# A change to a kernel

A Trainium2 kernel in raw Bass. Each change is traced through the code before it is run; then its result is given, and at the end why.

## The inputs

From the reference program:

~~~python
kernel_name = 'mk_adj_resnorm_d2_adj_r2_35a902'
_drawn_inputs = setup_inputs
def setup_inputs(seed: int=0):
    np.random.seed(seed)
    _w = jnp.asarray
    def _rec_inputs():
        import jax
        import jax.numpy as jnp
        _gk = jax.random.key(seed)
        x = 7.22e-05 + 1 * jax.random.normal(jax.random.fold_in(_gk, 1), (4096, 256), jnp.float32)
        _w = (1.0 + jnp.arange(4096, dtype=jnp.float32)) ** (-0.5)
        _w = _w / _w.mean()
        _pij = jnp.clip(0.00390625 * _w[:, None] * _w[None, :], 0.0, 1.0)
        _a = jax.random.uniform(jax.random.fold_in(_gk, 2), (4096, 4096)) < _pij
        _a = jnp.logical_or(_a, jnp.eye(4096, dtype=bool))
        _af = _a.astype(jnp.float32)
        _af = _af * jax.random.uniform(jax.random.fold_in(_gk, 3), (4096, 4096), jnp.float32, 0.05, 1)
        adj = _af
        return (x, adj)
    x, adj = _rec_inputs()
    def _L0_gnn_setup():
        import jax, jax.numpy as jnp
        import numpy as np
        N = 8192
        F_IN = 256
        F_OUT = 256
        key = jax.random.key(seed)
        k = jax.random.split(key, 6)
        h = jax.random.normal(k[0], (N, F_IN), dtype=jnp.float32)
        adj = jax.random.uniform(k[1], (N, N), dtype=jnp.float32)
        W_neigh = jax.random.normal(k[2], (F_OUT, F_IN), dtype=jnp.float32) * (1.0 / np.sqrt(F_IN))
        b_neigh = jax.random.normal(k[3], (F_OUT,), dtype=jnp.float32) * 0.01
        W_self = jax.random.normal(k[4], (F_OUT, F_IN), dtype=jnp.float32) * (1.0 / np.sqrt(F_IN))
        b_self = jax.random.normal(k[5], (F_OUT,), dtype=jnp.float32) * 0.01
        return {'h': h, 'adj': adj, 'W_neigh': W_neigh, 'b_neigh': b_neigh, 'W_self': W_self, 'b_self': b_self}
    _L0_gnn_all = _L0_gnn_setup()
    _L0_gnn_in = {k: v for k, v in _L0_gnn_all.items() if k in ('W_neigh', 'b_neigh', 'W_self', 'b_self')}
    del _L0_gnn_all
    def _L1_gnn_setup():
        import jax, jax.numpy as jnp
        import numpy as np
        N = 4096
        DIN = 256
        DOUT = 256
        key = jax.random.key(seed)
        k1, k2, k3 = jax.random.split(key, 3)
        x = jax.random.normal(k1, (N, DIN), dtype=jnp.float32)
        adj = jax.random.uniform(k2, (N, N), dtype=jnp.float32)
        W = jax.random.normal(k3, (DIN, DOUT), dtype=jnp.float32) * (1.0 / np.sqrt(DIN))
        b = jnp.zeros((DOUT,), dtype=jnp.float32)
        return {'x': x, 'adj': adj, 'W': W, 'b': b}
    _L1_gnn_all = _L1_gnn_setup()
    _L1_gnn_in = {k: v for k, v in _L1_gnn_all.items() if k in ('W', 'b')}
    del _L1_gnn_all
    return {'x': x, 'adj': adj, 'L0_gnn_W_neigh': _L0_gnn_in['W_neigh'], 'L0_gnn_b_neigh': _L0_gnn_in['b_neigh'], 'L0_gnn_W_self': _L0_gnn_in['W_self'], 'L0_gnn_b_self': _L0_gnn_in['b_self'], 'L1_gnn_W': _L1_gnn_in['W'], 'L1_gnn_b': _L1_gnn_in['b']}
def setup_inputs(seed=0):
    import zlib
    import numpy as np
    out = dict(_drawn_inputs(seed))
    spreads = {'L1_gnn_b': (0.0, 0.1)}
    factors = {'L0_gnn_b_neigh': 8.0, 'L0_gnn_b_self': 8.0}
    for name, (base, spread) in spreads.items():
        noise = np.random.default_rng([zlib.crc32(name.encode()), seed]).standard_normal(out[name].shape)
        drawn = base * np.exp(spread * noise) if base else spread * noise
        out[name] = jnp.asarray(drawn.astype(out[name].dtype))
    for name, factor in factors.items():
        out[name] = (out[name] * factor).astype(out[name].dtype)
    return out
~~~

## The kernel

This version passes the check below. Lines that stand in the diff are not repeated here, as marked.

~~~python
import numpy as np
import concourse.bass as bass
from concourse import mybir
from contextlib import ExitStack
N = 4096
F = 256
P = 128
FH = F // P
JT = N // P
IB = 512
NB = N // IB
TB = IB // P
UJ = 2
NU = JT // UJ
UW = UJ * IB
RING = 4
XC = 4
NXC = JT // XC
ZOWN = JT - TB
EPS_DEG = 1e-5
EPS_NORM = 1e-5
TINY = 1e-35
def build(nc, x_nat, xt_in, adj_in, wn_in, bn_in, ws_in, bs_in, w1_in, b1_in, out):
    f32 = mybir.dt.float32
    f32r = mybir.dt.float32r
    ALU = mybir.AluOpType
    ACT = mybir.ActivationFunctionType
    ctx = ExitStack()
    with ctx:
        def sb(name, shape, dt=f32):
            return ctx.enter_context(nc.sbuf_tensor(name, shape, dt))
        def sem(name):
            return ctx.enter_context(nc.semaphore(name))
        x1_dram = nc.dram_tensor("x1_scratch", [NB, TB, P, F], f32, kind="Internal").ap()
        xs = sb("xs", [P, JT, 2, F], f32r)
        zs = sb("zs", [P, ZOWN, 2, F], f32r)
        raw = sb("raw", [P, RING, UW])
        hi = sb("hi", [P, RING, UW], f32r)
        lo = sb("lo", [P, RING, UW], f32r)
        acc = sb("acc", [P, 2, UW])
        st_hi = sb("st_hi", [P, FH, IB], f32r)
# ... lines 42 to 48 stand in the diff
        bias0 = sb("bias0", [P, F])
        bias1 = sb("bias1", [P, F])
        bias_s = sb("bias_s", [P, F])
        ones = sb("ones", [P, 1])
        free_mark = sb("free_mark", [P, 1])
        root_in = sb("root_in", [P, 2 * TB])
        root = sb("root", [P, 2 * TB])
        inv_root = sb("inv_root", [P, 2 * TB])
        newton = sb("newton", [P, 2 * TB])
        rs = root_in[:, TB:2 * TB]
        rstd = inv_root[:, 0:TB]
        pos = sb("pos", [P, TB])
        rdeg = sb("rdeg", [P, TB])
        d_all = sb("d_all", [P, JT])
        d_cur = sb("d_cur", [P, TB])
        stats = sb("stats", [P, TB, 6])
        mv = sb("mv", [P, TB, 2])
        nmr = sb("nmr", [P, TB])
# ... lines 67 to 94 stand in the diff
            return zs[:, bass.ds(e * TB + t, 1)]
        def moving_weight(layer, part, k):
            if layer == 0:
                return wn[:, part, k, :]
            return (w1_lo if part else w1_hi)[:, k, :]
        def stationary(layer, part, jt, f):
            if layer == 0:
                return xs[:, jt, part, f * P:(f + 1) * P]
            src = zs[:, jt] if jt < ZOWN else xs[:, jt - ZOWN]
            return src[:, part, f * P:(f + 1) * P]
        def layers(eng, one_block, last_epilogue):
            for layer in range(2):
                one_block(layer, 0, 0, None if layer == 0 else (0, NB - 1))
                with eng.Fori(1, NB - 1, 2) as b:
                    one_block(layer, b, 1, (layer, b - 1))
                    one_block(layer, b + 1, 0, (layer, b))
                one_block(layer, NB - 1, 1, (layer, NB - 2))
            last_epilogue((1, NB - 1))
        @block.sync
        def _(sp):
            def load_x(c):
                if c >= 2:
# ... lines 117 to 158 stand in the diff
            pool.memset(ones[:, :], 1.0).then_inc(ones_set, 1)
# ... lines 160 to 176 stand in the diff
                                       scale=rstd[:, t:t + 1]).then_inc(x1_ready, 1)
                    act.wait_ge(x1_ready, (n + 1) * TB)
                    if layer == 0:
# ... lines 180 to 320 stand in the diff
                            dve.tensor_copy(a, raw[:, slot(u), :]).then_inc(acc_done, 1)
# ... lines 322 to 396 stand in the diff
    from concourse.bass_utils import run_bass_kernel_spmd
    as_np = np.asarray
    x, adj = as_np(x), as_np(adj)
    def contraction_rows(w):
        return np.ascontiguousarray(w.reshape(FH, P, F).transpose(1, 0, 2))
    arrays = {
        "x_nat": np.ascontiguousarray(x.reshape(NB, TB, P, F).transpose(0, 2, 1, 3)),
        "xt": np.ascontiguousarray(x.T.reshape(FH, P, NB, IB).transpose(2, 1, 0, 3)),
        "adj_t": np.ascontiguousarray(adj.T.reshape(NU, UJ, P, NB, IB).transpose(3, 0, 2, 1, 4))
                   .reshape(NB, NU, P, UW),
        "wn": contraction_rows(as_np(L0_gnn_W_neigh).T),
        "bn": as_np(L0_gnn_b_neigh),
        "ws": contraction_rows(as_np(L0_gnn_W_self).T),
        "bs": as_np(L0_gnn_b_self),
        "w1": contraction_rows(as_np(L1_gnn_W)),
        "b1": as_np(L1_gnn_b),
    }
    nc = bacc.Bacc("TRN2", target_bir_lowering=False, num_devices=1)
    args = [nc.dram_tensor(name, a.shape, mybir.dt.from_np(a.dtype), kind="ExternalInput").ap()
            for name, a in arrays.items()]
    out = nc.dram_tensor("out", (NB, TB, P, F), mybir.dt.float32, kind="ExternalOutput").ap()
    build(nc, *args, out)
    r = run_bass_kernel_spmd(nc, [arrays], core_ids=[0])
    return r.results[0]["out"].reshape(N, F)
~~~

## The check

Each version is built for the chip and then run in the instruction-level simulator with its race detector on. The run must end, and the outputs must be finite and agree with the reference within bounds. A version can fail by a data race, a semaphore race, a deadlock, NaN or inf, wrong values, a read of memory that it has not written, or a refusal by the build. The simulator fills memory that was never written with NaN and refuses most reads of bytes that still belong to an earlier tile.

## Change 1, to the kernel above

~~~diff
--- before.py
+++ after.py
@@ -42,7 +42,7 @@
         st_lo = sb("st_lo", [P, FH, IB], f32r)
         xt = sb("xt_sb", [P, FH, IB])
         wn = sb("wn_sb", [P, 2, FH, F], f32r)
-        ws = sb("ws_sb", [P, FH, F])
+        ws = sb("ws_sb", [P, 2, FH, F], f32r)
         w1_hi, w1_lo = xs[:, TB], xs[:, TB + 1]
         res = sb("res", [P, TB, F])
         tt = sb("tt", [P, TB, F])
@@ -67,28 +67,33 @@
         ps_main = [ctx.enter_context(nc.psum_tensor(f"ps_main{i}", [P, FH, IB], f32)) for i in range(2)]
         ps_epi = ctx.enter_context(nc.psum_tensor("ps_epi", [P, TB, 2 * F], f32))
         raw_full = [sem(f"raw_full{s}") for s in range(RING)]
+        x_first_full, xh_first, xl_first = sem("x_first_full"), sem("xh_first"), sem("xl_first")
         x_full = [sem(f"x_full{s}") for s in range(2)]
-        wn_full, w1_full, ws_full, bias_full = sem("wn_full"), sem("w1_full"), sem("ws_full"), sem("bias_full")
+        wn_full, ws_full, w1_full, bias_full = sem("wn_full"), sem("ws_full"), sem("w1_full"), sem("bias_full")
         xt_full, res_full = sem("xt_full"), sem("res_full")
         tt_stored = sem("tt_stored")
         ones_set = sem("ones_set")
         xh_ready, xl_ready = sem("xh_ready"), sem("xl_ready")
         wh_ready, wl_ready = sem("wh_ready"), sem("wl_ready")
+        xth_ready, xtl_ready = sem("xth_ready"), sem("xtl_ready")
         h_ready, l_ready, acc_done = sem("h_ready"), sem("l_ready"), sem("acc_done")
         unit_done = sem("unit_done")
         sth_ready, stl_ready = sem("sth_ready"), sem("stl_ready")
         rs_summed, rs_copied = sem("rs_summed"), sem("rs_copied")
-        self_done, tile_done, tile_read = sem("self_done"), sem("tile_done"), sem("tile_read")
+        tile_done, tile_read = sem("tile_done"), sem("tile_read")
         root_ready, root_taken = sem("root_ready"), sem("root_taken")
         norm_ready = sem("norm_ready")
         d_ready = sem("d_ready")
         x1_ready, zh_ready, z_ready = sem("x1_ready"), sem("zh_ready"), sem("z_ready")
+        half_done, y_ready = sem("half_done"), sem("y_ready")
         dve_chain = sem("dve_chain")
         block = ctx.enter_context(nc.Block())
         def slot(u):
             return u % RING
         def is_last(e):
             return isinstance(e, int) and e == NB - 1
+        def is_first(b):
+            return isinstance(b, int) and b == 0
         def z_tile(t, e):
             if is_last(e):
                 return xs[:, t:t + 1]
@@ -117,42 +122,54 @@
                     sp.wait_ge(xl_ready, c - 1)
                 dst = (res, tt)[c % 2]
                 sp.dma_start(dst[:, :, :], x_nat[c]).then_inc(x_full[c % 2], 16)
-            def one_block(layer, b, parity, epi):
-                g0 = b * NU + layer * NB * NU
-                for u in range(NU):
-                    if not (epi is None and u < RING):
-                        sp.wait_ge(l_ready, g0 + (u - RING + 1))
-                        if layer == 0:
-                            sp.wait_ge(acc_done, g0 + (u - RING + 1))
-                        elif epi[0] == 0 and u == 0:
-                            sp.wait_ge(acc_done, NB * NU)
-                    sp.dma_start(raw[:, slot(u), :], adj_in[b, u]).then_inc(raw_full[slot(u)], 16)
-                    if epi is None:
-                        if u % 2 == 0:
-                            load_x(u // 2)
-                        if u == 3:
-                            sp.dma_start(xt[:, :, 0:F], wn_in).then_inc(wn_full, 16)
-                            sp.dma_start(ws[:, :, :], ws_in).then_inc(ws_full, 16)
-                            for dst, src in ((bias0, bn_in), (bias_s, bs_in), (bias1, b1_in)):
-                                sp.dma_start(dst[:, :], src.rearrange("(a n) -> a n", a=1).to_broadcast([P, F]))\
-                                  .then_inc(bias_full, 16)
-                    elif u == 2:
-                        load_epilogue(*epi)
-                    elif u == 9 and epi[0] == 0 and is_last(epi[1]):
-                        sp.wait_ge(self_done, NB)
-                        sp.dma_start(xt[:, :, 0:F], w1_in).then_inc(w1_full, 16)
-            def load_epilogue(layer, e):
-                if layer == 0:
-                    sp.wait_ge(wl_ready, 1)
-                    sp.dma_start(xt[:, :, :], xt_in[e]).then_inc(xt_full, 16)
-                    sp.wait_ge(xl_ready, NXC)
+            def load_x_first():
+                sp.dma_start(res[:, 0:UJ, :], x_nat[0, :, 0:UJ, :]).then_inc(x_first_full, 16)
+            def load_weights():
+                sp.dma_start(xt[:, :, 0:F], wn_in).then_inc(wn_full, 16)
+                sp.dma_start(xt[:, :, F:2 * F], ws_in).then_inc(ws_full, 16)
+                for dst, src in ((bias0, bn_in), (bias_s, bs_in), (bias1, b1_in)):
+                    sp.dma_start(dst[:, :], src.rearrange("(a n) -> a n", a=1).to_broadcast([P, F]))\
+                      .then_inc(bias_full, 16)
+            def load_xt(b, u):
+                if u != (6 if is_first(b) else 3):
+                    return
+                if is_first(b):
+                    sp.wait_ge(wl_ready, 2)
+                sp.dma_start(xt[:, :, :], xt_in[b]).then_inc(xt_full, 16)
+            def load_residual(layer, e):
                 if layer == 1:
                     sp.wait_ge(tt_stored, (NB + 1) * 16)
                 rows = x_nat[e] if layer == 0 else x1_dram[e].rearrange("t p f -> p t f")
                 sp.dma_start(res[:, :, :], rows).then_inc(res_full, 16)
+            def one_block(layer, b, parity, epi):
+                g0 = b * NU + layer * NB * NU
+                for u in range(NU):
+                    if epi is None and u == 0:
+                        load_x_first()
+                    if not (epi is None and u < RING):
+                        sp.wait_ge(l_ready, g0 + (u - RING + 1))
+                        if layer == 0 or (is_first(b) and u < RING):
+                            sp.wait_ge(acc_done, g0 + (u - RING + 1))
+                    sp.dma_start(raw[:, slot(u), :], adj_in[b, u]).then_inc(raw_full[slot(u)], 16)
+                    if layer == 0:
+                        load_xt(b, u)
+                    if epi is None:
+                        if u == 0:
+                            sp.dma_start(res[:, UJ:XC, :], x_nat[0, :, UJ:XC, :]).then_inc(x_full[0], 16)
+                        elif u % 2 == 1 and u < NU - 1:
+                            load_x((u + 1) // 2)
+                        if u == 2:
+                            load_weights()
+                    elif u == 2:
+                        load_residual(*epi)
+                        if layer == 1 and is_first(b):
+                            sp.dma_start(xt[:, :, 0:F], w1_in).then_inc(w1_full, 16)
             def last_epilogue(epi):
-                load_epilogue(*epi)
-                sp.wait_ge(tt_stored, (2 * NB + 1) * 16)
+                load_residual(*epi)
+                for t in range(TB // 2):
+                    sp.wait_ge(y_ready, t + 1)
+                    sp.dma_start(out[NB - 1, t], tt[:, t, :]).then_inc(tt_stored, 16)
+                sp.wait_ge(tt_stored, (2 * NB + TB) * 16)
             layers(sp, one_block, last_epilogue)
         @block.gpsimd
         def _(pool):
@@ -160,17 +177,24 @@
             pool.memset(free_mark[:, :], 0.0).then_inc(tt_stored, 16)
         @block.scalar
         def _(act):
-            def epilogue(layer, e, v):
+            def split_hi(dst, src):
+                return act.activation(dst, src, ACT.Copy)
+            def prologue(b, v):
+                if v == 9:
+                    act.wait_ge(xt_full, (b + 1) * 16)
+                    if not is_first(b):
+                        act.wait_ge(tile_done, b * TB)
+                    split_hi(st_hi[:, :, :], xt[:, :, :]).then_inc(xth_ready, 1)
+            def epilogue(layer, e, parity, v):
                 n = e + layer * NB
                 if v == 3:
                     act.wait_ge(unit_done, (n + 1) * NU)
-                    ps = ps_main[parity_of[0]]
-                    act.activation(st_hi[:, :, :], ps[:, :, :], ACT.Copy).then_inc(sth_ready, 1)
-                if v == 10:
+                    split_hi(st_hi[:, :, :], ps_main[parity][:, :, :]).then_inc(sth_ready, 1)
+                if v == 11:
                     act.wait_ge(root_ready, n + 1)
                     m = 2 * TB if layer == 0 else TB
                     act.activation(root[:, 0:m], root_in[:, 0:m], ACT.Sqrt).then_inc(root_taken, 1)
-                if v == 12:
+                if v == 13:
                     act.wait_ge(norm_ready, n + 1)
                     for t in range(TB):
                         act.activation(tt[:, t, :], tt[:, t, :], ACT.Identity, bias=nmr[:, t:t + 1],
@@ -180,141 +204,207 @@
                         for t in range(TB):
                             act.activation(z_tile(t, e)[:, 0, 0, :], tt[:, t, :], ACT.Copy,
                                            scale=d_cur[:, t:t + 1]).then_inc(zh_ready, 1)
-                        act.dma_start(x1_dram[e].rearrange("t p f -> p t f"), tt[:, :, :]).then_inc(tt_stored, 16)
-                    else:
-                        act.dma_start(out[e].rearrange("t p f -> p t f"), tt[:, :, :]).then_inc(tt_stored, 16)
-            parity_of = [0]
+                    dst = (x1_dram if layer == 0 else out)[e]
+                    act.dma_start(dst.rearrange("t p f -> p t f"), tt[:, :, :]).then_inc(tt_stored, 16)
             def one_block(layer, b, parity, epi):
-                parity_of[0] = 1 - parity
                 g0 = b * NU + layer * NB * NU
                 k0 = b * (NU // RING) + layer * NB * (NU // RING)
                 for u in range(NU):
                     if epi is None:
-                        if u % 2 == 0:
+                        if u == 0:
+                            act.wait_ge(x_first_full, 16)
+                            split_hi(xs[:, 0:UJ, 0, :], res[:, 0:UJ, :]).then_inc(xh_first, 1)
+                        elif u == 1 or u % 2 == 0:
                             c = u // 2
+                            at = slice(c * XC if c else UJ, (c + 1) * XC)
+                            rows = slice(0 if c else UJ, XC)
                             act.wait_ge(x_full[c % 2], 16 * (c // 2 + 1))
-                            act.activation(xs[:, c * XC:(c + 1) * XC, 0, :], (res, tt)[c % 2][:, :, :],
-                                           ACT.Copy).then_inc(xh_ready, 1)
+                            split_hi(xs[:, at, 0, :], (res, tt)[c % 2][:, rows, :]).then_inc(xh_ready, 1)
                         if u == 5:
                             act.wait_ge(wn_full, 16)
-                            act.activation(wn[:, 0], xt[:, :, 0:F], ACT.Copy).then_inc(wh_ready, 1)
+                            split_hi(wn[:, 0], xt[:, :, 0:F]).then_inc(wh_ready, 1)
+                            act.wait_ge(ws_full, 16)
+                            split_hi(ws[:, 0], xt[:, :, F:2 * F]).then_inc(wh_ready, 1)
                     else:
-                        epilogue(*epi, u)
-                        if epi[0] == 0 and is_last(epi[1]) and u == 11:
+                        epilogue(*epi, 1 - parity, u)
+                        if layer == 1 and is_first(b) and u == 6:
                             act.wait_ge(w1_full, 16)
-                            act.activation(w1_hi, xt[:, :, 0:F], ACT.Copy).then_inc(wh_ready, 1)
+                            split_hi(w1_hi, xt[:, :, 0:F]).then_inc(wh_ready, 1)
+                    if layer == 0:
+                        prologue(b, u)
                     act.wait_ge(raw_full[slot(u)], (k0 + (u // RING + 1)) * 16)
                     if not (epi is None and u < RING):
                         act.wait_ge(unit_done, g0 + (u - RING + 1))
-                    act.activation(hi[:, slot(u), :], raw[:, slot(u), :], ACT.Copy).then_inc(h_ready, 1)
+                    split_hi(hi[:, slot(u), :], raw[:, slot(u), :]).then_inc(h_ready, 1)
             def last_epilogue(epi):
-                parity_of[0] = 1
-                for v in range(NU):
-                    epilogue(*epi, v)
+                for f in range(FH):
+                    act.wait_ge(half_done, f + 1)
+                    split_hi(st_hi[:, f, :], ps_main[1][:, f, :]).then_inc(sth_ready, 1)
+                act.wait_ge(root_ready, 2 * NB)
+                act.activation(root[:, 0:TB], root_in[:, 0:TB], ACT.Sqrt).then_inc(root_taken, 1)
+                act.wait_ge(norm_ready, 2 * NB)
+                for t in range(TB // 2, TB):
+                    act.activation(tt[:, t, :], tt[:, t, :], ACT.Identity, bias=nmr[:, t:t + 1],
+                                   scale=rstd[:, t:t + 1]).then_inc(x1_ready, 1)
+                for i, t in enumerate(range(TB // 2, TB)):
+                    act.wait_ge(x1_ready, (2 * NB - 1) * TB + i + 1)
+                    act.dma_start(out[NB - 1, t], tt[:, t, :]).then_inc(tt_stored, 16)
             layers(act, one_block, last_epilogue)
-        LINKS = (3 + 3 * TB + 5, 1 + 2 * TB + 5)
+        LINKS = (4 + 3 * TB + 5, 1 + 2 * TB + 5)
         @block.vector
         def _(dve):
-            parity_of = [0]
             links = [0, 0]
             def link(ins):
                 links[0] += 1
-                ins.then_inc(dve_chain, 1)
+                return ins.then_inc(dve_chain, 1)
+            def linked():
                 dve.wait_ge(dve_chain, links[1] + links[0])
-            def epilogue(layer, e, v):
-                n = e + layer * NB
-                if v == 0:
-                    links[0] = 0
-                links[1] = e * LINKS[layer] + (NB * LINKS[0] if layer else 0)
-                if v == 3:
-                    dve.wait_ge(sth_ready, n + 1)
-                    ps = ps_main[parity_of[0]]
-                    dve.tensor_tensor(st_lo[:, :, :], ps[:, :, :], st_hi[:, :, :].bitcast(f32),
-                                      ALU.subtract).then_inc(stl_ready, 1)
-                if v == 4 and layer == 0:
+            def split_lo(dst, src, hi_part):
+                return dve.tensor_tensor(dst, src, hi_part.bitcast(f32), ALU.subtract)
+            def prologue(b, v, p):
+                if (v, p) == (9, 1):
+                    dve.wait_ge(xth_ready, b + 1)
+                    split_lo(st_lo[:, :, :], xt[:, :, :], st_hi[:, :, :]).then_inc(xtl_ready, 1)
+            def begin(layer, e):
+                links[0], links[1] = 0, e * LINKS[layer] + (NB * LINKS[0] if layer else 0)
+            def degrees(e, p):
+                if p == 0:
                     dve.wait_ge(rs_summed, e + 1)
                     link(dve.tensor_copy(rs, ps_epi[:, TB - 1, 0:TB]))
+                if p == 1:
+                    linked()
                     link(dve.tensor_scalar(rdeg[:, :], rs, EPS_DEG, None, ALU.add))
+                    dve.tensor_scalar(pos[:, :], rs, 0.0, None, ALU.is_gt).then_inc(rs_copied, 1)
+                if p == 2:
+                    linked()
                     link(dve.reciprocal(rdeg[:, :], rdeg[:, :]))
-                    dve.tensor_scalar(pos[:, :], rs, 0.0, None, ALU.is_gt).then_inc(rs_copied, 1)
-                    dve.tensor_scalar(rs, rs, TINY, None, ALU.max)
-                if v == 4 and layer == 1:
+                    link(dve.tensor_scalar(rs, rs, TINY, None, ALU.max))
+            def scale_product(layer, n, t):
+                dve.wait_ge(tile_done, n * TB + (t + 1))
+                if t == 0:
+                    dve.wait_ge(tt_stored, (n + 1) * 16)
+                    linked()
+                ins = dve.scalar_tensor_tensor(
+                    out=tt[:, t, :], in0=ps_epi[:, t, 0:F], scalar=(rdeg, d_cur)[layer][:, t:t + 1],
+                    in1=(bias0, bias1)[layer][:, :], op0=ALU.mult, op1=ALU.add)
+                if layer == 0:
+                    link(ins)
+                else:
+                    ins.then_inc(tile_read, 1)
+            def add_self(n, t):
+                linked()
+                dve.tensor_tensor(tt[:, t, :], ps_epi[:, t, F:2 * F], tt[:, t, :], ALU.add)\
+                   .then_inc(tile_read, 1)
+            def add_residual(n, t):
+                if t == 0:
+                    dve.wait_ge(res_full, (n + 1) * 16)
+                dve.wait_ge(tile_read, n * TB + (t + 1))
+                link(dve.scalar_tensor_tensor(out=tt[:, t, :], in0=tt[:, t, :], scalar=0.0, in1=res[:, t, :],
+                                              op0=ALU.max, op1=ALU.add))
+            def take_stats(t):
+                linked()
+                link(dve.bn_stats(stats[:, t, :], tt[:, t, :]))
+            def aggregate(ts):
+                for t in ts:
+                    last = dve.bn_aggr(mv[:, t, :], stats[:, t, :])
+                link(last)
+            def root_argument():
+                linked()
+                dve.tensor_scalar(root_in[:, 0:TB], mv[:, :, 1], EPS_NORM, None, ALU.add).then_inc(root_ready, 1)
+            def newton_step(layer, n, step):
+                m = 2 * TB if layer == 0 else TB
+                r, q, a = inv_root[:, 0:m], newton[:, 0:m], root_in[:, 0:m]
+                if step == 0:
+                    dve.wait_ge(root_taken, n + 1)
+                    link(dve.reciprocal(r, root[:, 0:m]))
+                if step == 1:
+                    linked()
+                    link(dve.scalar_tensor_tensor(out=q, in0=a, scalar=-0.5, in1=r, op0=ALU.mult, op1=ALU.mult))
+                if step == 2:
+                    linked()
+                    link(dve.tensor_tensor(q, q, r, ALU.mult))
+                if step == 3:
+                    linked()
+                    link(dve.scalar_tensor_tensor(out=r, in0=q, scalar=1.5, in1=r, op0=ALU.add, op1=ALU.mult))
+            def norm_scales(layer, e):
+                linked()
+                if layer == 0:
+                    r_sum = inv_root[:, TB:2 * TB]
+                    dve.tensor_tensor(d_cur[:, :], r_sum, pos[:, :], ALU.mult).then_inc(d_ready, 1)
+                    dve.tensor_tensor(d_all[:, bass.ds(e * TB, TB)], r_sum, pos[:, :], ALU.mult)
+                dve.scalar_tensor_tensor(out=nmr[:, :], in0=mv[:, :, 0], scalar=-1.0, in1=rstd,
+                                         op0=ALU.mult, op1=ALU.mult).then_inc(norm_ready, 1)
+            def z_lo(n, e, t):
+                dve.wait_ge(zh_ready, n * TB + (t + 1))
+                z = z_tile(t, e)
+                dve.scalar_tensor_tensor(out=z[:, 0, 1, :], in0=tt[:, t, :], scalar=d_cur[:, t:t + 1],
+                                         in1=z[:, 0, 0, :].bitcast(f32), op0=ALU.mult,
+                                         op1=ALU.subtract).then_inc(z_ready, 1)
+            def epilogue(layer, e, parity, v, p):
+                n = e + layer * NB
+                if (v, p) == (0, 0):
+                    begin(layer, e)
+                if (v, p) == (3, 0):
+                    dve.wait_ge(sth_ready, n + 1)
+                    split_lo(st_lo[:, :, :], ps_main[parity][:, :, :], st_hi[:, :, :]).then_inc(stl_ready, 1)
+                if v == 4 and layer == 0:
+                    degrees(e, p)
+                if (v, p) == (4, 0) and layer == 1:
                     link(dve.tensor_copy(d_cur[:, :], d_all[:, bass.ds(e * TB, TB)]))
                 if 5 <= v < 5 + TB:
-                    t = v - 5
-                    dve.wait_ge(tile_done, n * TB + (t + 1))
-                    if t == 0:
-                        dve.wait_ge(tt_stored, (n + 1) * 16)
-                    row, prod = tt[:, t, :], ps_epi[:, t]
+                    if p == 0:
+                        scale_product(layer, n, v - 5)
+                    if p == 1 and layer == 0:
+                        add_self(n, v - 5)
+                    if p == 2:
+                        add_residual(n, v - 5)
+                if 6 <= v < 6 + TB and p == 1:
+                    take_stats(v - 6)
+                if (v, p) == (5 + TB, 2):
+                    linked()
+                if (v, p) == (10, 1):
+                    aggregate(range(TB))
+                if (v, p) == (10, 2):
+                    root_argument()
+                if (v, p) in ((11, 1), (11, 2), (12, 0), (12, 1)):
+                    newton_step(layer, n, 2 * (v - 11) + p - (1 if v == 11 else 0))
+                if (v, p) == (12, 2):
+                    norm_scales(layer, e)
+                if v >= 14 and p in (0, 2) and layer == 0:
+                    z_lo(n, e, 2 * (v - 14) + p // 2)
+            def one_block(layer, b, parity, epi):
+                g0 = b * NU + layer * NB * NU
+                def place(u, p):
+                    if epi is not None:
+                        epilogue(*epi, 1 - parity, u, p)
                     if layer == 0:
-                        link(dve.scalar_tensor_tensor(out=row, in0=prod[:, 0:F], scalar=rdeg[:, t:t + 1],
-                                                      in1=bias0[:, :], op0=ALU.mult, op1=ALU.add))
-                        dve.tensor_tensor(row, prod[:, F:2 * F], row, ALU.add).then_inc(tile_read, 1)
-                        dve.wait_ge(tile_read, n * TB + (t + 1))
-                    else:
-                        dve.scalar_tensor_tensor(out=row, in0=prod[:, 0:F], scalar=d_cur[:, t:t + 1],
-                                                 in1=bias1[:, :], op0=ALU.mult, op1=ALU.add)\
-                           .then_inc(tile_read, 1)
-                        dve.wait_ge(tile_read, n * TB + (t + 1))
-                    if t == 0:
-                        dve.wait_ge(res_full, (n + 1) * 16)
-                    link(dve.scalar_tensor_tensor(out=row, in0=row, scalar=0.0, in1=res[:, t, :],
-                                                  op0=ALU.max, op1=ALU.add))
-                    link(dve.bn_stats(stats[:, t, :], row))
-                if v == 9:
-                    for t in range(TB):
-                        last = dve.bn_aggr(mv[:, t, :], stats[:, t, :])
-                    link(last)
-                    dve.tensor_scalar(root_in[:, 0:TB], mv[:, :, 1], EPS_NORM, None, ALU.add)\
-                       .then_inc(root_ready, 1)
-                if v == 10:
-                    m = 2 * TB if layer == 0 else TB
-                    dve.wait_ge(root_taken, n + 1)
-                    r, q, a = inv_root[:, 0:m], newton[:, 0:m], root_in[:, 0:m]
-                    link(dve.reciprocal(r, root[:, 0:m]))
-                    link(dve.scalar_tensor_tensor(out=q, in0=a, scalar=-0.5, in1=r, op0=ALU.mult, op1=ALU.mult))
-                    link(dve.tensor_tensor(q, q, r, ALU.mult))
-                    link(dve.scalar_tensor_tensor(out=r, in0=q, scalar=1.5, in1=r, op0=ALU.add, op1=ALU.mult))
-                    if layer == 0:
-                        r_sum = inv_root[:, TB:2 * TB]
-                        dve.tensor_tensor(d_cur[:, :], r_sum, pos[:, :], ALU.mult).then_inc(d_ready, 1)
-                        dve.tensor_tensor(d_all[:, bass.ds(e * TB, TB)], r_sum, pos[:, :], ALU.mult)
-                    dve.scalar_tensor_tensor(out=nmr[:, :], in0=mv[:, :, 0], scalar=-1.0, in1=rstd,
-                                             op0=ALU.mult, op1=ALU.mult).then_inc(norm_ready, 1)
-                if v == 13 and layer == 0:
-                    for t in range(TB):
-                        dve.wait_ge(zh_ready, n * TB + (t + 1))
-                        z = z_tile(t, e)
-                        dve.scalar_tensor_tensor(out=z[:, 0, 1, :], in0=tt[:, t, :], scalar=d_cur[:, t:t + 1],
-                                                 in1=z[:, 0, 0, :].bitcast(f32), op0=ALU.mult,
-                                                 op1=ALU.subtract).then_inc(z_ready, 1)
-            def one_block(layer, b, parity, epi):
-                parity_of[0] = 1 - parity
-                g0 = b * NU + layer * NB * NU
+                        prologue(b, u, p)
                 for u in range(NU):
                     if epi is None:
-                        if u % 2 == 0:
+                        if u == 0:
+                            dve.wait_ge(xh_first, 1)
+                            split_lo(xs[:, 0:UJ, 1, :], res[:, 0:UJ, :], xs[:, 0:UJ, 0, :]).then_inc(xl_first, 1)
+                        elif u == 1 or u % 2 == 0:
                             c = u // 2
+                            at = slice(c * XC if c else UJ, (c + 1) * XC)
+                            rows = slice(0 if c else UJ, XC)
                             dve.wait_ge(xh_ready, c + 1)
-                            at = slice(c * XC, (c + 1) * XC)
-                            dve.tensor_tensor(xs[:, at, 1, :], (res, tt)[c % 2][:, :, :],
-                                              xs[:, at, 0, :].bitcast(f32), ALU.subtract).then_inc(xl_ready, 1)
+                            split_lo(xs[:, at, 1, :], (res, tt)[c % 2][:, rows, :], xs[:, at, 0, :])\
+                                .then_inc(xl_ready, 1)
                         if u == 5:
-                            dve.wait_ge(wh_ready, 1)
-                            dve.tensor_tensor(wn[:, 1], xt[:, :, 0:F], wn[:, 0].bitcast(f32),
-                                              ALU.subtract).then_inc(wl_ready, 1)
+                            for i, (w, cols) in enumerate(((wn, slice(0, F)), (ws, slice(F, 2 * F)))):
+                                dve.wait_ge(wh_ready, i + 1)
+                                split_lo(w[:, 1], xt[:, :, cols], w[:, 0]).then_inc(wl_ready, 1)
                         if u == 7:
                             dve.wait_ge(bias_full, 48)
                             dve.tensor_tensor(bias0[:, :], bias0[:, :], bias_s[:, :], ALU.add)
-                    else:
-                        epilogue(*epi, u)
-                        if epi[0] == 0 and is_last(epi[1]) and u == 11:
-                            dve.wait_ge(wh_ready, 2)
-                            dve.tensor_tensor(w1_lo, xt[:, :, 0:F], w1_hi.bitcast(f32),
-                                              ALU.subtract).then_inc(wl_ready, 1)
+                    elif layer == 1 and is_first(b) and u == 6:
+                        dve.wait_ge(wh_ready, 3)
+                        split_lo(w1_lo, xt[:, :, 0:F], w1_hi).then_inc(wl_ready, 1)
+                    place(u, 0)
                     dve.wait_ge(h_ready, g0 + (u + 1))
-                    dve.tensor_tensor(lo[:, slot(u), :], raw[:, slot(u), :], hi[:, slot(u), :].bitcast(f32),
-                                      ALU.subtract).then_inc(l_ready, 1)
+                    split_lo(lo[:, slot(u), :], raw[:, slot(u), :], hi[:, slot(u), :]).then_inc(l_ready, 1)
+                    place(u, 1)
                     if layer == 0:
                         a = acc[:, parity, :]
                         if u == 0:
@@ -322,75 +412,102 @@
                         else:
                             dve.wait_ge(acc_done, g0 + u)
                             dve.tensor_tensor(a, a, raw[:, slot(u), :], ALU.add).then_inc(acc_done, 1)
+                    place(u, 2)
+                assert epi is None or links[0] == LINKS[epi[0]], links
             def last_epilogue(epi):
-                parity_of[0] = 1
-                for v in range(NU):
-                    epilogue(*epi, v)
+                layer, e = epi
+                n = e + layer * NB
+                begin(layer, e)
+                link(dve.tensor_copy(d_cur[:, :], d_all[:, e * TB:(e + 1) * TB]))
+                for f in range(FH):
+                    dve.wait_ge(sth_ready, n + 1 + f)
+                    split_lo(st_lo[:, f, :], ps_main[1][:, f, :], st_hi[:, f, :]).then_inc(stl_ready, 1)
+                for t in range(TB):
+                    scale_product(layer, n, t)
+                    add_residual(n, t)
+                    take_stats(t)
+                linked()
+                aggregate(range(TB))
+                root_argument()
+                for step in range(4):
+                    newton_step(layer, n, step)
+                norm_scales(layer, e)
+                dve.wait_ge(norm_ready, 2 * NB)
+                for t in range(TB // 2):
+                    dve.tensor_scalar(tt[:, t, :], tt[:, t, :], rstd[:, t:t + 1], nmr[:, t:t + 1],
+                                      ALU.mult, ALU.add).then_inc(y_ready, 1)
             layers(dve, one_block, last_epilogue)
         @block.tensor
         def _(pe):
-            def epilogue(layer, e, u):
+            def product(ps, rows, weight):
+                passes = [(st_hi, 0), (st_hi, 1), (st_lo, 0)]
+                for k in range(FH):
+                    for q, (st, part) in enumerate(passes):
+                        last = pe.matmul(ps, st[:, k, rows], weight(part, k),
+                                         start=(k == 0 and q == 0), stop=(k == FH - 1 and q == 2))
+                return last
+            def prologue(b, u):
+                if 9 <= u < 9 + TB:
+                    t = u - 9
+                    if t == 0:
+                        pe.wait_ge(wl_ready, 2)
+                        pe.wait_ge(xtl_ready, b + 1)
+                    product(ps_epi[:, t, F:2 * F], slice(t * P, (t + 1) * P), lambda part, k: ws[:, part, k, :])
+            def epilogue(layer, e, parity, u):
                 n = e + layer * NB
-                par = parity_of[0]
                 if u == 0 and layer == 0:
                     pe.wait_ge(acc_done, (e + 1) * NU)
                     pe.wait_ge(ones_set, 1)
                     for t in range(TB):
                         for q in range(UJ):
                             at = q * IB + t * P
-                            last = pe.matmul(ps_epi[:, TB - 1, t:t + 1], acc[:, par, at:at + P], ones[:, :],
+                            last = pe.matmul(ps_epi[:, TB - 1, t:t + 1], acc[:, parity, at:at + P], ones[:, :],
                                              start=(q == 0), stop=(q == UJ - 1))
                     last.then_inc(rs_summed, 1)
                 if 1 <= u < 1 + TB:
                     t = u - 1
                     if t == 0:
                         pe.wait_ge(stl_ready, n + 1)
-                        if layer == 1:
-                            pe.wait_ge(wl_ready, 2)
-                        else:
-                            pe.wait_ge(wl_ready, 1)
-                            pe.wait_ge(ws_full, 16)
-                            pe.wait_ge(xt_full, (e + 1) * 16)
                     if t == TB - 1 and layer == 0:
                         pe.wait_ge(rs_copied, e + 1)
-                    rows = slice(t * P, (t + 1) * P)
-                    if layer == 0:
-                        for k in range(FH):
-                            last = pe.matmul(ps_epi[:, t, F:2 * F], xt[:, k, rows], ws[:, k, :],
-                                             start=(k == 0), stop=(k == FH - 1))
-                        if t == TB - 1:
-                            last.then_inc(self_done, 1)
-                    passes = [(st_hi, 0), (st_hi, 1), (st_lo, 0)]
-                    for k in range(FH):
-                        for q, (st, part) in enumerate(passes):
-                            last = pe.matmul(ps_epi[:, t, 0:F], st[:, k, rows], moving_weight(layer, part, k),
-                                             start=(k == 0 and q == 0), stop=(k == FH - 1 and q == 2))
-                    last.then_inc(tile_done, 1)
-            parity_of = [0]
+                    product(ps_epi[:, t, 0:F], slice(t * P, (t + 1) * P),
+                            lambda part, k: moving_weight(layer, part, k)).then_inc(tile_done, 1)
             def one_block(layer, b, parity, epi):
-                parity_of[0] = 1 - parity
                 g0 = b * NU + layer * NB * NU
                 ps = ps_main[parity]
                 for u in range(NU):
-                    if epi is None and u % 2 == 0:
-                        pe.wait_ge(xl_ready, u // 2 + 1)
+                    if epi is None:
+                        if u == 0:
+                            pe.wait_ge(xl_first, 1)
+                        elif u == 1 or u % 2 == 0:
+                            pe.wait_ge(xl_ready, u // 2 + 1)
                     if layer == 1 and epi[0] == 0:
                         pe.wait_ge(z_ready, UJ * (u + 1))
+                    if layer == 1 and epi[0] == 1 and isinstance(epi[1], int) is False and u == 0:
+                        pe.wait_ge(wl_ready, 3)
                     pe.wait_ge(l_ready, g0 + (u + 1))
-                    for q in range(UJ):
+                    ends = layer == 1 and is_last(b) and u == NU - 1
+                    for f, q in [(f, q) for f in range(FH) for q in range(UJ)]:
                         jt = u * UJ + q
                         cols = slice(q * IB, (q + 1) * IB)
-                        for f in range(FH):
-                            for i, (part, mov) in enumerate(((0, hi), (0, lo), (1, hi))):
-                                last = pe.matmul(ps[:, f, :], stationary(layer, part, jt, f), mov[:, slot(u), cols],
-                                                 start=(jt == 0 and i == 0), stop=(jt == JT - 1 and i == 2))
-                    last.then_inc(unit_done, 1)
+                        for i, (part, mov) in enumerate(((0, hi), (0, lo), (1, hi))):
+                            last = pe.matmul(ps[:, f, :], stationary(layer, part, jt, f), mov[:, slot(u), cols],
+                                             start=(jt == 0 and i == 0), stop=(jt == JT - 1 and i == 2))
+                        if ends and q == UJ - 1:
+                            last.then_inc(half_done, 1)
+                    if not ends:
+                        last.then_inc(unit_done, 1)
                     if epi is not None:
-                        epilogue(*epi, u)
+                        epilogue(*epi, 1 - parity, u)
+                    if layer == 0:
+                        prologue(b, u)
             def last_epilogue(epi):
-                parity_of[0] = 1
-                for u in range(NU):
-                    epilogue(*epi, u)
+                n = 2 * NB - 1
+                for t in range(TB):
+                    if t == 0:
+                        pe.wait_ge(stl_ready, n + FH)
+                    product(ps_epi[:, t, 0:F], slice(t * P, (t + 1) * P),
+                            lambda part, k: moving_weight(1, part, k)).then_inc(tile_done, 1)
             layers(pe, one_block, last_epilogue)
 def kernel(x, adj, L0_gnn_W_neigh, L0_gnn_b_neigh, L0_gnn_W_self, L0_gnn_b_self, L1_gnn_W, L1_gnn_b):
     import concourse.bacc as bacc
~~~

### Trace

1. Hunks in order.
   - `ws` becomes a split f32r pair.
   - Semaphores are added for the first x half, ws, the xt split and the tail. `self_done` goes.
   - SP loads are reordered: `load_x_first`, `load_weights`, `load_xt`, `load_residual`, `w1_in`.
   - ACT gains `prologue`. The sqrt moves to v=11 and normalisation to v=13.
   - DVE work is spread over places p=0,1,2, and `LINKS` changes.
   - PE computes the self product from st_hi/st_lo in `prologue` at u=9..12, and the unit loop becomes f-outer.
   - The last epilogue is written separately on every engine.

2. Space, since `ws` doubles. Per partition in bytes: xs 65536, zs 57344, raw/hi/lo 49152, acc 8192, st_hi/st_lo 8192, xt/wn/ws/res/tt 20480, biases 3072. That is 211968. Small tensors: ones 4, free_mark 4, four root tensors 128, pos/rdeg 32, d_all 128, d_cur 16, stats 96, mv 32, nmr 16, giving 456. The total is 212424 against about 208 KiB, the usable size the Trainium skill's SBUF page gives. Rounding each small one to 32 bytes gives 212544. It fits, by a thin margin. PSUM is unchanged: 2+2+4 banks.

3. First chunk. SP sends res[0:2] to `x_first_full`, then raw 0, then res[2:4] to `x_full[0]`. Odd u=1,3,..,13 send chunks 1..7. ACT and DVE take chunk 0's rest at u=1 and chunk c at u=2c. `load_x(2)` at SP u=3 waits `xl_ready` 1, set by DVE at u=1 after its u=0 split, so res is free. PE u=0 waits `xl_first`; u=1 waits `xl_ready` 1 for jt 2,3; u=2 waits 2 for jt 4,5. These agree. ACT u=4 needs x_full[0]≥32, sent at SP u=3, so no cycle forms.

4. Weights. wn and ws land in the two halves of xt under separate semaphores; ACT raises `wh_ready` to 1 and 2, and DVE raises `wl_ready` to 1 and 2. `load_xt(0)` at SP u=6 waits `wl_ready` 2. Does that stall? DVE u=5 needs units 0..4 and weights, all sent by SP before u=6. No. For b≥1, at u=3, SP has waited `l_ready` g0+0, so DVE has passed (9,1) of the earlier block, and DVE's own wait on `xth_ready` covers ACT's read. xt is free.

5. Is st_hi overwritten while PE uses it? ACT's prologue at v=9 waits `tile_done` b*TB, all four products of e=b-1. DVE's st_lo write waits `xth_ready`, downstream of that. At the next v=3, ACT waits `unit_done` (n+1)*NU; the self products at u=9..12 precede unit 15, and the Trainium skill's TensorE page says matmuls complete in program order. Closed both ways.

6. Does the self product collide with the previous tile's reads in ps_epi bank t? PE's prologue has no `tile_read` wait. It waits `xtl_ready` b+1, raised by DVE at (9,1). Before that, `add_residual` at (8,2) waited `tile_read` n*TB+4, so every PSUM read had completed. The missing direct wait is covered.

7. Flags. Self tile 3 fills bank 3 columns 256..511 in block e; the degree sums then write columns 0..3 with start, and product 3 writes 0..255 with start. By the Trainium skill's PSUM page a start clears the bank's bits, not its data, and the self group has already ended. DVE copies columns 0..3 at (4,0); `rs_copied` is raised at (4,1) after `linked()`, and PE waits for it before tile 3. `add_self` runs after `tile_done`, which follows the self matmuls. Data survives.

8. Chain. Layer 0: degrees 4, three per tile 12, aggregate 1, Newton 4: 21 = `4 + 3*TB + 5`. Layer 1: 1+8+5 = 14. The Newton steps (11,1),(11,2),(12,0),(12,1) map to 0..3. Every dependent read has a preceding `linked()`: recip after rdeg, stats after the residual, aggregate after the (9,2) `linked()`, norm scales after step 3. `add_residual` waits `tile_read` instead. Only DVE raises `dve_chain`.

9. Cross-engine order at v=10..15: `root_ready` at (10,2), ACT sqrt before hi 11, DVE lo 11, then `root_taken` at (11,1). Norm scales at (12,2) precede ACT v=13. z tiles come at (14,0),(14,2),(15,0),(15,2). In layer 1 block 0, PE u=14 needs `z_ready` 30, met by t=0,1; hi 14 and 15 need only unit_done g0+11 and g0+12. No loop of waits.

10. Residual and layer switch. The removed `xl_ready` NXC wait guarded res: at block 1 u=2 SP has `l_ready` 15, so DVE finished unit 14 and chunk 6, the last in res. Layer 1's raw 0..3 wait `acc_done` 125..128, covering the last acc reads. `w1_in` overwrites xt with `l_ready` 127 seen, past block 7's split. w1_hi/lo replace xs[:,4..5] at u=6, after all layer 0 units. PE waits `wl_ready` 3 where `epi[1]` is a loop value, the first being block 1, ahead of its epilogue.

11. Tail. Layer 1 block 7 raises `half_done` after f=0,q=1 and f=1,q=1. ACT reads bank 0 while PE fills bank 1, so banks differ. `sth_ready` and `stl_ready` reach 15+2=17; DVE waits 16 and 17, PE waits n+FH=17. `tile_read` of n=14 precedes via DVE order and `stl_ready`. `unit_done` lacks the last increment, but the largest ACT wait is g0+12.

12. Final stores. DVE writes tt 0,1 with rstd and nmr after `norm_ready` 16; ACT writes tt 2,3 and waits `x1_ready` 61 and 62. `tt_stored`: 1 mark + 15 stores + 2 + 2 = 20 increments of 16, equal to 2*NB+TB=20. `scale_product` at n=15 needs 16, available without the tail stores. `tensor_scalar` with two fp32 pointer scalars is legal, both sharing a dtype as the Trainium skill's Vector page asks.

13. Forecast: no fault survives. The riskiest new access is the self product into ps_epi without a direct `tile_read` wait, closed by `pe.wait_ge(xtl_ready, b + 1)` behind DVE's `tile_read` wait. The remaining doubt is the few hundred bytes of SBUF left.

Verdict before the run: it passes the check (chance of passing: 80 in 100).

### Result

The version passed the check.

## Why change 1 passed

A near version failed with a data race:

~~~text
RaceCondition: Single-core race (core 0)
READ(xs) without proper synchronization with prior op WRITE(xs) which is Activation instruction #6, but this READ is only synchronized with Activation instructions through #5.
Prior Instruction I-858 : ACT Activation wait:S[x_full1]>=16 out=[dt.float32r@xs_set+2048:[[16384, 128], [512, 4], [1, 256]]] in=[dt.float32@tt_set:[[1024, 128], [1, 1024]], 0, 1, 0] func=ActivationFunctionType.Copy  update:S[xh_ready]++1
[cut]
~~~

From that version to this one:

~~~diff
--- before.py
+++ after.py
@@ -183,4 +183,6 @@
                 if v == 9:
                     act.wait_ge(xt_full, (b + 1) * 16)
+                    if not is_first(b):
+                        act.wait_ge(tile_done, b * TB)
                     split_hi(st_hi[:, :, :], xt[:, :, :]).then_inc(xth_ready, 1)
             def epilogue(layer, e, parity, v):
@@ -213,5 +215,5 @@
                             act.wait_ge(x_first_full, 16)
                             split_hi(xs[:, 0:UJ, 0, :], res[:, 0:UJ, :]).then_inc(xh_first, 1)
-                        elif u % 2 == 1:
+                        elif u == 1 or u % 2 == 0:
                             c = u // 2
                             at = slice(c * XC if c else UJ, (c + 1) * XC)
@@ -361,6 +363,7 @@
                 if (v, p) == (5 + TB, 2):
                     linked()
+                if (v, p) == (10, 1):
                     aggregate(range(TB))
-                if (v, p) == (10, 1):
+                if (v, p) == (10, 2):
                     root_argument()
                 if (v, p) in ((11, 1), (11, 2), (12, 0), (12, 1)):
@@ -382,5 +385,5 @@
                             dve.wait_ge(xh_first, 1)
                             split_lo(xs[:, 0:UJ, 1, :], res[:, 0:UJ, :], xs[:, 0:UJ, 0, :]).then_inc(xl_first, 1)
-                        elif u % 2 == 1:
+                        elif u == 1 or u % 2 == 0:
                             c = u // 2
                             at = slice(c * XC if c else UJ, (c + 1) * XC)
@@ -477,6 +480,6 @@
                         if u == 0:
                             pe.wait_ge(xl_first, 1)
-                        elif u % 2 == 1 or u == 2:
-                            pe.wait_ge(xl_ready, (u + 1) // 2)
+                        elif u == 1 or u % 2 == 0:
+                            pe.wait_ge(xl_ready, u // 2 + 1)
                     if layer == 1 and epi[0] == 0:
                         pe.wait_ge(z_ready, UJ * (u + 1))
~~~

The place where this change could most easily break is the staggered split of x in block 0. PE unit `u` reads tiles 2u and 2u+1, which lie in chunk `u // 2`. ACT and DVE now split chunk c at `u == 1 or u % 2 == 0`, so chunk 1 (tiles 4 to 7) is split at u=2. PE runs `pe.wait_ge(xl_ready, u // 2 + 1)`, which is 2 at u=2.

The near version split at `u % 2 == 1`, so chunk 1 came at u=3. PE at u=2 waited only `(u + 1) // 2` = 1, which is chunk 0. The message fits: the write goes to `xs_set+2048`, and 2048 elements at 512 per tile is tile 4, read from `tt` after `x_full1`, so it is chunk 1. ACT's order there was first split, hi 0, chunk 0, hi 1, hi 2, then chunk 1 as #6. A reader synchronized through #5 has only hi 2 behind it, which `l_ready` 3 gives. The message does not name the reader; PE's unit 2 matmul is likely.

The deciding rule comes from the code and the message: a consumer's count must cover the chunk it reads.

On a chip. No chip run of this version is shown, and a pass in the simulator leaves that open.

The trace in hindsight. The forecast was right. Step 3 decided it: of its counts, `xl_ready` 1 at u=1 and 2 at u=2, the near version had the first and missed the second. Step 1 counts a semaphore for ws among those added, but `ws_full` was there before; the hunk only moves it within its line. Step 13 names another access as the riskiest; its closing line holds. Step 8 overstates "Every dependent read has a preceding `linked()`": `z_lo` reads `d_cur` with none after `norm_scales`; `zh_ready`, downstream of `norm_ready`, guards it. Its sums 21 and 14 recount correctly, as do the 212424 bytes of step 2, `l_ready` 15 and 127 in step 10, 17 in step 11, and 61, 62 and 20 in step 12. The pass settles the space doubt of steps 2 and 13 for this build.

To carry over. When a change moves a producer's chunks to other loop trips, tabulate for each consumer trip the chunk it reads, the count it waits for and the trip that produces it, above all for the irregular first trips.
